# A change to a kernel

A Trainium2 kernel in raw Bass. Each change is traced through the code before it is run; then its result is given, and at the end why.

## The inputs

The reference program's inputs, by name, type and shape:

~~~text
x: float32 [8, 256, 512]
ctx_2048: float32 [8, 256, 512]
L0_xattn_ssm_kernel: float32 [32, 512]
L0_xattn_D: float32 [32]
L0_ffn_gate_w: float32 [16, 512]
L0_ffn_w_gate: float32 [16, 512, 352]
L0_ffn_w_up: float32 [16, 512, 352]
L0_ffn_w_down: float32 [16, 352, 512]
L0_ffn_sw_gate: float32 [512, 704]
L0_ffn_sw_up: float32 [512, 704]
L0_ffn_sw_down: float32 [704, 512]
~~~

## The kernel

This version passes the check below. Parts that the changes do not touch are left out, as marked.

~~~python
import concourse.bass as bass
from concourse import mybir
from contextlib import ExitStack
fp32 = mybir.dt.float32
fp32r = mybir.dt.float32r
bf16 = mybir.dt.bfloat16
int32 = mybir.dt.int32
ALU = mybir.AluOpType
ACT = mybir.ActivationFunctionType
AX = mybir.AxisListType
P = 128
PASSES = ((0, 0), (0, 1), (1, 0))
def wait(eng, sem, value):
    if not (isinstance(value, int) and value <= 0):
        eng.wait_ge(sem, value)
def xattn_moe_kernel(nc, x, ctx, taps, skip, gate_w, w_gate, w_up, w_down, sw_gate, sw_up, sw_down, out):
    B, ROWS, L = x.shape
    H = taps.shape[0]
    HD = ROWS // H
    E, _, I = w_gate.shape
    IS = sw_gate.shape[1]
    CAP, TOPK, EPS = 256, 4, 1e-5
    T = B * ROWS
    LB = L // P
    GH = 4
    GR = GH * HD
    NG = H // GH
    TR = P // B
    TT = GR // TR
    GT = TT * P
    PAIRS = HD * (HD + 1) // 2
    PW = PAIRS * B
    POFF = [B * sum(HD - d for d in range(s)) for s in range(HD + 1)]
    TW = P + L
    SJ = -(-IS // P)
    SK = [min(P, IS - j * P) for j in range(SJ)]
    ORDER = [SJ - 1] + list(range(SJ - 1))
    REST = SK[-1]
    UP = IS + E
    EJ = -(-I // P)
    EK = [min(P, I - j * P) for j in range(EJ)]
    HALVES = CAP // P
    NT = NG * TT
# ... lines 44 to 49 stand in the diff
    xn_g = xn_dram.rearrange("(b g t r) l -> g t r b l", b=B, t=TT, r=TR)
    out_g = out.rearrange("b (g t r) l -> g t r b l", t=TT, r=TR)
    out_rows = out.rearrange("b r l -> (b r) l")
# ... lines 53 to 55 left out
    with es:
        def sem(name):
            return es.enter_context(nc.semaphore(name))
# ... lines 59 to 62 left out
        def place(name, shape, dt):
# ... lines 64 to 67 left out
            t = nc.alloc_sbuf_tensor_at(name, shape, dt, offset=cursor[0])
# ... lines 69 to 100 left out
        sw = place("sw", [P, LB, 2, UP + IS], fp32r)
# ... lines 102 to 110 left out
        sw_raw = place("sw_raw", [P, 2, 2 * IS], fp32)
        cursor[0] = ffn_end
        yo = place("yo", [P, TT, L], fp32)
        x1 = place("x1", [P, 2, TT, L], fp32)
# ... lines 115 to 120 left out
        kT = place("kT", [P, 2, LB, GR * B], fp32)
        spare_end = cursor[0] - LB * GR * B * 4
        qT = place("qT", [P, 2, LB, GR * B], fp32)
        kv = place("kv", [P, 2, LB, PW], fp32)
        kvh = place("kvh", [P, 2, LB, PW], fp32r)
        kvl = place("kvl", [P, 2, LB, PW], fp32r)
        toep = [place(f"toep{n}", [P, 2, L], fp32r) for n in range(2)]
# ... lines 128 to 132 left out
        pad = place("pad", [H, TW], fp32)
        padhl = place("padhl", [H, 2, TW], fp32r)
        skip_t = place("skip_t", [H, 1], fp32)
# ... lines 136 to 162 left out
        raw_d0 = place("raw_d0", [P, EJ, L], fp32)
        xg = [place(f"xg{k}", [P, HALVES, L], fp32) for k in range(2)]
# ... lines 165 to 174 left out
        raw_d = [raw_d0, place("raw_d1", [P, EJ, L], fp32)]
        ew = [ew0, place("ew1", [P, LB, 2, 2 * I], fp32r)]
        assert cursor[0] <= shared_at + LB * 2 * (UP + IS) * 4
        ed = [ed0, place("ed1", [P, EJ, 2, L], fp32r)]
        xgT = [xT, place("xgT1", [P, LB, 2, CAP], fp32r)]
        def raw_down(piece):
            return x1[:, 1, :, :] if piece == LB + 1 else yo[:]
        yb = es.enter_context(nc.psum_tensor("yb", [P, LB, 512], fp32))
        gu = es.enter_context(nc.psum_tensor("gu", [P, 2, 512], fp32))
        mb = es.enter_context(nc.psum_tensor("mb", [P, 2, 512], fp32))
# ... lines 185 to 192 stand in the diff
        xn_out, out_out = sem("xn_out"), sem("out_out")
        raw_in = [sem("raw_in0"), sem("raw_in1")]
        rawd_in = [sem("rawd_in0"), sem("rawd_in1")]
# ... lines 196 to 199 left out
        gate_t, gate_h, gate_l = sem("gate_t"), sem("gate_h"), sem("gate_l")
        sw_h, sw_l = sem("sw_h"), sem("sw_l")
        sw_lp = sem("sw_lp")
        x_pow, t_pow = sem("x_pow"), sem("t_pow")
# ... lines 204 to 210 stand in the diff
        conv_half, d_half = sem("conv_half"), sem("d_half")
        d_mul, d_sum = sem("d_mul"), sem("d_sum")
        o_tr = sem("o_tr")
# ... lines 214 to 227 left out
        xg_zero = sem("xg_zero")
        dec = [sem("dec0"), sem("dec1"), sem("dec2")]
# ... lines 230 to 242 stand in the diff
        block = es.enter_context(nc.Block())
        @block.sync
        def _(sp):
            def load_group(g, parts="cx"):
                for t in range(TT):
                    if "c" in parts:
                        sp.dma_start(c_t[:, t, :], c_g[g, t]).then_inc(ctx_in, 16)
                for t in range(TT):
                    if "x" in parts:
                        sp.dma_start(x_t[:, bass.ds(g % 3, 1), t, :].rearrange("p s l -> p (s l)"),
                                     x_g[g, t]).then_inc(x_in, 16)
            def load_toep(n, k):
# ... lines 255 to 265 stand in the diff
                        sp.dma_start(raw_down(piece)[0:SK[j], h, :], sw_down[j * P:j * P + SK[j], :])\
                            .then_inc(sd_in[(piece - LB) % 2], 16)
                        if j == SJ - 1:
                            sp.dma_start(raw_down(piece)[REST:2 * REST, h, :], sw_down[j * P:IS, :])\
                                .then_inc(sd_in[(piece - LB) % 2], 16)
            def store(dst_g, src, g, done, signal, count):
                for t in range(TT):
                    wait(sp, done, count + t + 1)
                    sp.dma_start(dst_g[g, t], src[:, t, :]).then_inc(signal, 16)
            def steps(g, heads, post, chunk, ahead):
                for hl in range(GH):
                    if heads:
                        n = GH * g + hl
                        if not (isinstance(n, int) and n + 2 >= H):
                            sp.wait_ge(conv, n + 1)
                            load_toep(n + 2, hl % 2)
                    if hl == 0 and post:
                        store(xn_g, xn, g - 1, t_nrm, xn_out, TT * (g - 1))
                    if hl == 0 and chunk:
                        store(out_g, yo, g - 2, dn_ok, out_out, TT * (g - 2))
                    if hl == 1 and ahead:
# ... lines 287 to 326 stand in the diff
            store(xn_g, xn, 0, t_nrm, xn_out, 0)
            sp.wait_ge(x1_ok, TT)
            sp.wait_ge(c_tr, TT * 3)
            load_group(3)
            sp.wait_ge(conv, 7)
            load_toep(8, 0)
            sp.wait_ge(conv, 8)
            load_toep(9, 1)
            steps(2, True, True, True, True)
            with sp.Fori(3, NG - 2) as g:
                steps(g, True, True, True, True)
            steps(NG - 2, True, True, True, False)
            steps(NG - 1, True, True, True, False)
            steps(NG, False, True, True, False)
# ... lines 341 to 347 left out
            sp.wait_ge(conv, H)
# ... lines 349 to 371 left out
        def _(pe):
            def transposes(dst, src):
                for c in range(LB):
                    last = pe.transpose(dst[:, c * P:(c + 1) * P], src(c), ident[:])
# ... lines 376 to 392 stand in the diff
                        rhs = (kvh, kvl)[b]
                        last = pe.matmul(yb[:, lb, 0:PW], toep[s][:, a, d:d + P], rhs[:, s, m, :],
                                         start=(i == 0), stop=(i == len(steps) - 1))
                last.then_inc(conv, 1)
            def prep_ctx(g):
                pe.wait_ge(ctx_in, 32 * g + 32)
                wait(pe, n_l, TT * (g - 1))
                for t in range(TT):
                    wait(pe, q_ev, TT * (g - 1) + t + 1)
                    transposes(mb[:, t, :], lambda c: c_t[:, t, c * P:(c + 1) * P]).then_inc(c_tr, 1)
            def prep_q(g):
                wait(pe, lg_ok, g - 1)
                for t in range(TT):
                    pe.wait_ge(x_nrm, TT * g + t + 1)
                    pe.wait_ge(k_ev, TT * g + t + 1)
                    transposes(mb[:, t, :], lambda c: xq[:, t, (LB - 1 - c) * P:(LB - c) * P]).then_inc(q_tr, 1)
            def mixed_out(g, nq):
                pe.wait_ge(d_sum, GH * (g + 1))
                for t in range(TT):
                    wait(pe, q_ev, TT * nq + t + 1)
                    last = transposes(mb[:, t, :], lambda c: oT[:, LB - 1 - c, t * P:(t + 1) * P])
                    last.then_inc(o_tr, 1)
            def normalised(g):
                for t in range(TT):
                    pe.wait_ge(t_nrm, TT * g + t + 1)
                    pe.wait_ge(x1_ok, TT * g + t + 1)
                    transposes(mb[:, t, :], lambda c: xn[:, t, c * P:(c + 1) * P]).then_inc(n_tr, 1)
            def router_waits(g):
                pe.wait_ge(lgT_ok, g + 1)
                pe.wait_ge(n_l, TT * g + TT)
                if not isinstance(g, int) or g < NG - 1:
                    pe.wait_ge(k_ev, TT * g + TT * 2)
            def router(g):
                at = SK[-1]
# ... lines 427 to 430 left out
            def gate_up(g, i):
                j = ORDER[i]
                if isinstance(g, int) and g == 0 and i == 0:
                    pe.wait_ge(sw_h, LB)
# ... lines 435 to 453 left out
            def down(g, tiles=range(TT)):
                last_chunk = isinstance(g, int) and g == NG - 1
                if isinstance(g, int) and g == 0:
                    pe.wait_ge(sw_h, SW_PIECES)
# ... lines 458 to 475 left out
            def steps(g, prep, post, chunk):
                convolve(GH * g, 0)
                if post:
                    mixed_out(g - 1, g)
                if chunk:
                    down(g - 2)
                if post and chunk:
                    normalised(g - 1)
                convolve(GH * g + 1, 1)
                if post and not chunk:
                    normalised(g - 1)
                if prep:
                    prep_ctx(g + 1)
                if post:
                    gate_up(g - 1, 0)
                    gate_up(g - 1, 1)
                convolve(GH * g + 2, 2)
                if post:
                    router_waits(g - 1)
                    gate_up(g - 1, 2)
                    router(g - 1)
                    gate_up(g - 1, 3)
                if prep:
                    prep_q(g + 1)
                convolve(GH * g + 3, 3)
                if post:
                    gate_up(g - 1, 4)
                    gate_up(g - 1, 5)
# ... lines 504 to 508 left out
            pe.wait_ge(q_ev, TT)
            for c in range(LB):
                last = pe.transpose(mb[:, 0, c * E:(c + 1) * E], gate_rows[:, c * P:(c + 1) * P], ident[0:E, 0:E])
            last.then_inc(gate_t, 1)
            convolve(1, 1)
            pe.wait_ge(gate_h, 1)
# ... lines 515 to 548 left out
            def rows_t(e, k):
                pe.wait_ge(rows_in[k], 16 * HALVES * ((e - k) // 2) + 16 * HALVES if isinstance(e, int)
                           else e * (8 * HALVES) + (16 - 8 * k) * HALVES)
                for h in range(HALVES):
                    wait(pe, g_l, HALVES * e - HALVES + h + 1)
                    transposes(yb[:, h, :], lambda c: xg[k][:, h, c * P:(c + 1) * P]).then_inc(g_tr, 1)
# ... lines 555 to 608 left out
                unit(e, e % 2, True, True)
            unit(E - 2, 0, True, False)
            last_unit(E - 1, 1)
# ... lines 612 to 622 stand in the diff
                    for h in range(2):
                        j = 2 * (piece - LB) + h
                        m = SK[j] if j < SJ - 1 else 2 * REST
                        last = act.activation(sd[0:m, j, 0, :], raw_down(piece)[0:m, h, :], ACT.Copy)
                    last.then_inc(sw_h, 1)
            def norm(dst, src, t, rs, nb, signal):
                act.activation(dst, src, ACT.Identity, bias=nb[:, t:t + 1], scale=rs[:, t:t + 1]).then_inc(signal, 1)
            def norm_q(g, tiles=range(TT)):
                act.wait_ge(x_rs, g + 1)
                for t in tiles:
                    wait(act, q_tr, TT * (g - 1) + t + 1)
                    norm(xq[:, t, ::-1], x_t[:, bass.ds(g % 3, 1), t, :].rearrange("p s l -> p (s l)"), t,
                         xrs, xnb, x_nrm)
            def norm_tokens(g):
# ... lines 637 to 639 left out
                for t in range(TT):
                    norm(xn[:, t, :], x1[:, bass.ds(g % 2, 1), t, :].rearrange("p s l -> p (s l)"), t,
                         trs, tnb, t_nrm)
            def evacuate(dst, g, arrived, signal, free, free_at):
                for t in range(TT):
                    act.wait_ge(arrived, TT * g + t + 1)
                    wait(act, free, free_at)
# ... lines 647 to 657 stand in the diff
                act.wait_ge(gu_mm, SJ * g + i + 1)
                wait(act, mid_ok, SJ * g + max(i - 1, 0))
                act.activation(sil[0:m, i % 2, :], gu[0:m, i % 2, 0:GT], ACT.Silu).then_inc(sil_ok, 1)
                if i == 0:
                    wait(act, lg_tr, g)
                    act.activation(lgT[m:m + E, :], gu[m:m + E, 0, 0:GT], ACT.Copy).then_inc(lgT_ok, 1)
            def round_mid(g, i):
# ... lines 665 to 668 left out
                act.activation(midh[0:m, j, :], mid[0:m, i % 2, :], ACT.Copy).then_inc(mid_h, 1)
            def round_tokens(g):
                for t in range(TT):
                    act.wait_ge(n_tr, TT * g + t + 1)
                    wait(act, gu_mm, SJ * g)
                    act.activation(xT[:, :, 0, t * P:(t + 1) * P], mb[:, t, :].rearrange("p (c k) -> p c k", c=LB),
                                   ACT.Copy).then_inc(n_h, 1)
            def keep_scores(g):
                act.wait_ge(lg_tr, g + 1)
                act.activation(logits[:, bass.ds(g, 1), :].rearrange("p a e -> p (a e)"), mb[:, 1, 0:TT * E],
                               ACT.Copy).then_inc(lg_ok, 1)
# ... lines 680 to 683 left out
            def steps(g, prep, post, extra=()):
                for piece in extra[0:1]:
                    split_shared(piece)
                early = isinstance(g, int) and g == 1
                if not early:
                    round_kv(GH * g + 2, 0)
                if post:
                    norm_tokens(g - 1)
# ... lines 692 to 701 stand in the diff
                    split_shared(piece)
                if not early:
                    round_kv(GH * g + 3, 1)
                if prep:
                    evacuate(kT, g + 1, c_tr, k_ev, kv_m, GH * g - 1)
                if post:
# ... lines 708 to 710 left out
                if early:
                    round_kv(GH * g + 3, 1)
                if prep and not early:
                    round_kv(GH * g + 4, 0)
                if prep:
                    norm_q(g + 1)
                if post:
                    keep_scores(g - 1)
                for piece in extra[2:3]:
                    if piece:
                        split_shared(piece)
                if post:
                    for i in range(2, 4):
                        silu(g - 1, i)
                        round_mid(g - 1, i)
                        if early and i == 2:
                            round_kv(GH * g + 4, 0)
                if prep:
                    evacuate(qT, g + 1, q_tr, q_ev, d_mul, GH * g)
                    round_kv(GH * g + 5, 1)
                for piece in extra[3:4]:
                    split_shared(piece)
                if post:
                    for i in range(4, 6):
# ... lines 735 to 746 stand in the diff
                steps(g, True, True)
            steps(NG - 1, False, True)
            norm_tokens(NG - 1)
# ... lines 750 to 753 left out
            def split_w(e, k, c):
                act.wait_ge(raw_in[k], 32 * ((e - k) // 2) + 32 if isinstance(e, int) else e * 16 + (32 - 16 * k))
                wait(act, e_mm, EJ * e - EJ)
                act.activation(ew[k][:, c, 0, :], raw_w[k][:, c, :], ACT.Copy).then_inc(ew_h, 1)
            def split_d(e, k):
                act.wait_ge(rawd_in[k], 32 * ((e - k) // 2) + 32 if isinstance(e, int) else e * 16 + (32 - 16 * k))
                wait(act, e_dn, HALVES * e - HALVES)
                act.activation(ed[k][:, 0:2, 0, :], raw_d[k][:, 0:2, :], ACT.Copy)
                act.activation(ed[k][0:EK[2], 2, 0, :], raw_d[k][0:EK[2], 2, :], ACT.Copy).then_inc(ed_h, 1)
            def weigh(e, k):
                if isinstance(e, int) and e == 0:
# ... lines 765 to 767 left out
                for h in range(HALVES):
                    act.wait_ge(e_dn, HALVES * e + h + 1)
                    wait(act, added, 16 * HALVES * (e - 1))
                    act.activation(weighed[k][:, h, :], mb[:, h, :], ACT.Copy, scale=slot_wts[:, e, h:h + 1]).then_inc(e_ok, 1)
            def round_rows(e, k):
                for h in range(HALVES):
                    act.wait_ge(g_tr, HALVES * e + h + 1)
                    wait(act, e_mm, EJ * e - EJ)
                    act.activation(xgT[k][:, :, 0, h * P:(h + 1) * P],
                                   yb[:, h, :].rearrange("p (c n) -> p c n", c=LB), ACT.Copy).then_inc(g_h, 1)
# ... lines 778 to 782 left out
            def e_round(e, k, j):
# ... lines 784 to 786 left out
                act.activation(midh[0:m, EJ * k + j, :], mid[0:m, s, :], ACT.Copy).then_inc(e_midh, 1)
# ... lines 788 to 831 left out
        def _(pool):
# ... lines 833 to 837 left out
            pool.memset(pad[:], 0.0).then_inc(pad_ok, 1)
# ... lines 839 to 843 left out
            const(pool.iota(colmod_i[:], [[0, TR], [1, B]], base=0, channel_multiplier=0))
# ... lines 845 to 849 left out
            def inverse(rs, nb, ve, nm, steps, ready, count, used, signal):
                pool.wait_ge(ready, count)
                wait(pool, used, TT * (count - 1))
                pool.tensor_tensor(rs[:], ve[:], half_neg[:], ALU.pow).then_inc(steps, 1)
                pool.wait_ge(steps, count)
                pool.tensor_tensor(nb[:], nm[:], rs[:], ALU.mult).then_inc(signal, 1)
            def inverse_x(g):
                inverse(xrs, xnb, xve, xnm, x_pow, x_stat, g + 1, x_nrm, x_rs)
            def inverse_t(g):
                inverse(trs, tnb, tve, tnm, t_pow, t_stat, g + 1, t_nrm, t_rs)
# ... lines 860 to 870 stand in the diff
                    last = pool.tensor_tensor(kv[:, s, :, POFF[d]:POFF[d] + w], src[:, :, 0:w],
# ... lines 872 to 879 stand in the diff
            def low_mid(g, i):
                j = ORDER[i]
# ... lines 882 to 884 left out
                pool.tensor_tensor(midl[0:m, j, :], mid[0:m, i % 2, :], midh[0:m, j, :].bitcast(fp32), ALU.subtract)\
                    .then_inc(mid_l, 1)
# ... lines 887 to 893 stand in the diff
                if chunk:
# ... lines 895 to 910 stand in the diff
                    low_mid(g - 1, 1)
                if prep:
                    inverse_x(g + 1)
                    if post and not chunk:
                        pairs(GH * g + 4, g + 1, 0)
                    low_kv(GH * g + 4, 0)
                    pairs(GH * g + 5, g + 1, 1)
                if post:
                    low_mid(g - 1, 2)
# ... lines 920 to 929 stand in the diff
                steps(g, True, True, True)
            steps(NG - 1, False, True, True)
            low_mid(NG - 2, 4)
            low_mid(NG - 2, 5)
            inverse_t(NG - 1)
            pool.wait_ge(conv, H)
# ... lines 936 to 941 left out
            def gather(e, k):
# ... lines 943 to 946 left out
                for h in range(HALVES):
                    pool.indirect_dma_start(xg[k][:, h, :], None, xn_dram,
                                            bass.IndirectOffsetOnAxis(slot_rows[:, e, h:h + 1], 0),
                                            bounds_check=T - 1, oob_is_err=False).then_inc(rows_in[k], 16)
            def scatter(e, k):
# ... lines 952 to 954 left out
                for h in range(HALVES):
# ... lines 956 to 959 left out
                    pool.indirect_dma_start(out_rows, bass.IndirectOffsetOnAxis(slot_rows[:, e, h:h + 1], 0),
                                            weighed[k][:, h, :], None, bounds_check=T - 1, oob_is_err=False,
                                            compute_op=ALU.add).then_inc(added, 16)
# ... lines 963 to 980 left out
        def _(dve):
            links = [0]
            def link(ins):
                links[0] += 1
# ... lines 985 to 995 stand in the diff
                    for h in range(2):
                        j = 2 * (piece - LB) + h
                        last = dve.tensor_tensor(sd[0:SK[j], j, 1, :], raw_down(piece)[0:SK[j], h, :],
                                                 sd[0:SK[j], j, 0, :].bitcast(fp32), ALU.subtract)
                    last.then_inc(sw_l, 1)
            def stats(tile, st, mv, ve, nm, signal):
# ... lines 1002 to 1007 left out
                dve.tensor_scalar(nm[:], mv[:, :, 0:1].rearrange("p t a -> p (t a)"), -1.0, None, ALU.mult)
                dve.tensor_scalar(ve[:], mv[:, :, 1:2].rearrange("p t a -> p (t a)"), EPS, None, ALU.add)\
                    .then_inc(signal, 1)
            def x_tile(g, t):
                return x_t[:, bass.ds(g % 3, 1), t, :].rearrange("p s l -> p (s l)")
            def x1_tile(g, t):
                return x1[:, bass.ds(g % 2, 1), t, :].rearrange("p s l -> p (s l)")
# ... lines 1015 to 1019 left out
            def multiply(n, g, hl):
                s = hl % 2
                dve.wait_ge(conv_half if by_halves(n) else conv, n + 1)
                dve.wait_ge(q_ev, TT * g + TT)
                wait(dve, d_sum, n - 1)
                q = qT[:, bass.ds(g % 2, 1), :, hl * HD * B:(hl + 1) * HD * B].rearrange("p s c w -> p (s c) w")
                def blocks(lo, hi):
                    for d in range(HD):
                        w = (HD - d) * B
                        last = dve.tensor_tensor(prod[:, s, lo:hi, d * B:HD * B, d],
                                                 yb[:, lo:hi, POFF[d]:POFF[d] + w], q[:, lo:hi, 0:w], ALU.mult)
                        if d:
                            last = dve.tensor_tensor(prod[:, s, lo:hi, 0:w, HD - d],
                                                     yb[:, lo:hi, POFF[d]:POFF[d] + w], q[:, lo:hi, d * B:HD * B],
                                                     ALU.mult)
                    return last
                if by_halves(n):
                    blocks(0, LB // 2).then_inc(d_half, 1)
                    dve.wait_ge(conv, n + 1)
                    blocks(LB // 2, LB).then_inc(d_mul, 1)
                else:
                    blocks(0, LB).then_inc(d_mul, 1)
            def add_up(n, g, hl):
                s = hl % 2
                dve.wait_ge(d_mul, n + 1)
                wait(dve, o_tr, TT * g)
                dve.tensor_reduce(oT[:, :, hl * HD * B:(hl + 1) * HD * B],
# ... lines 1047 to 1052 stand in the diff
                    dve.tensor_tensor(x1_tile(g, t), mb[:, t, ::-1], x_tile(g, t), ALU.add).then_inc(x1_ok, 1)
                dve.wait_ge(x1_ok, TT * g + TT)
                wait(dve, t_rs, g)
                dve.tensor_copy(carrier_d[:, 0:1], carrier_d[:, 1:2])
                stats(lambda t: x1_tile(g, t), tstat, tmv, tve, tnm, t_stat)
            def low_tokens(g):
                for t in range(TT):
# ... lines 1060 to 1062 left out
                    dve.tensor_tensor(xT[:, :, 1, cols], mb[:, t, :].rearrange("p (c n) -> p c n", c=LB),
                                      xT[:, :, 0, cols].bitcast(fp32), ALU.subtract).then_inc(n_l, 1)
            def middle(g, i):
# ... lines 1066 to 1071 left out
                dve.tensor_tensor(mid[0:m, i % 2, :], sil[0:m, i % 2, :], gu[0:m, i % 2, GT:2 * GT], ALU.mult)\
                    .then_inc(mid_ok, 1)
            def low_rest(g):
                dve.wait_ge(mid_h, SJ * g + 1)
                wait(dve, dn_mm, TT * g)
                dve.tensor_tensor(midh[REST:2 * REST, SJ - 1, :], mid[0:REST, 0, :],
                                  midh[0:REST, SJ - 1, :].bitcast(fp32), ALU.subtract).then_inc(rest_l, 1)
            def chunk_sum(g, tiles=range(TT)):
                for t in tiles:
                    dve.wait_ge(dn_mm, TT * g + t + 1)
                    wait(dve, out_out, 16 * TT * g)
                    dve.tensor_tensor(yo[:, t, :], gu[:, t, :], x1_tile(g, t), ALU.add).then_inc(dn_ok, 1)
# ... lines 1084 to 1087 left out
            def scores(i):
                tiles = ROUND[i]
                dve.wait_ge(lg_ok, tiles.stop // TT)
                src = logits[:].rearrange("p g (t e) -> p (g t) e", e=E)[:, tiles, :]
                link(dve.tensor_reduce(r_max[:, tiles], src, AX.X, ALU.max))
                dve.tensor_tensor(rep[:, tiles, 0:E], src,
                                  r_max[:, tiles].unsqueeze(2).broadcast_to([P, width(tiles), E]),
                                  ALU.subtract).then_inc(rt, 1)
            def start_round_one():
                dve.wait_ge(c_tr, TT * NG)
                dve.wait_ge(q_tr, TT * NG)
                dve.wait_ge(kv_m, GH * (NG - 1) - 1)
# ... lines 1100 to 1151 left out
            def places():
# ... lines 1153 to 1161 left out
                link(dve.scalar_tensor_tensor(out=in_half[:, 1, :], in0=rank[:], scalar=float(CAP), in1=wtmp[:],
                                              op0=ALU.is_lt, op1=ALU.mult))
            def values(first, last):
                cols = slice(first * NT, last * NT)
                for h in range(HALVES):
                    end = dve.tensor_tensor(VH[:, cols, h, :], V[:, cols, :],
                                            in_half[:, h, cols].unsqueeze(2)
                                            .broadcast_to([P, cols.stop - cols.start, 6]), ALU.mult)
                link(end)
            def steps(g, prep, post, chunk, extra=()):
                if chunk:
                    add_x(g - 1)
                if not prep:
                    start_round_one()
                multiply(GH * g, g, 0)
                if post and not chunk:
                    add_x(g - 1)
                if chunk:
                    chunk_sum(g - 2, [0])
                add_up(GH * g, g, 0)
                if chunk:
                    chunk_sum(g - 2, [1])
                if isinstance(g, int) and g == 0:
# ... lines 1185 to 1196 stand in the diff
                        middle(g - 1, 2 * hl - 2)
                    add_up(GH * g + hl, g, hl)
                    if post and hl == 1:
# ... lines 1200 to 1206 stand in the diff
                            split_shared(piece)
                    if not prep and hl == 1:
                        softmax(0)
                        find(0)
            dve.memset(carrier_d[:], 0.0)
# ... lines 1212 to 1230 stand in the diff
            link(dve.tensor_copy(row_f[:], row_i[:]))
            dve.tensor_scalar(later_row[:], col_i[:], row_f[:, 0:1], None, ALU.is_gt)
# ... lines 1233 to 1240 stand in the diff
                steps(g, True, True, True)
            steps(NG - 1, False, True, True)
            add_x(NG - 1)
# ... lines 1244 to 1249 left out
            def one_hot(e):
                wait(dve, sl_mm, e)
                places_e = rank_in[:, bass.ds(e * NT, NT)]
                dve.tensor_tensor(onehot[:], iota_c[:].unsqueeze(1).broadcast_to([P, NT, P]),
                                  places_e.unsqueeze(2).broadcast_to([P, NT, P]), ALU.is_equal).then_inc(oh_ok, 1)
            def decode(e, k):
                dve.wait_ge(sl_mm, e + 1)
                wait(dve, dec[2], e)
                dve.tensor_copy(slot_f[:], yb[:, 2, 0:6 * HALVES].rearrange("p (h c) -> p h c", c=6))\
# ... lines 1259 to 1261 left out
                dve.scalar_tensor_tensor(out=slot_a[:], in0=col(0), scalar=float(ROWS), in1=col(1),
                                         op0=ALU.mult, op1=ALU.add).then_inc(dec[0], 1)
                dve.tensor_reduce(slot_wts[:, e, :], slot_f[:, :, 3:6], AX.X, ALU.add)
                dve.wait_ge(dec[0], e + 1)
                dve.scalar_tensor_tensor(out=slot_b[:], in0=col(2), scalar=-FAR, in1=slot_a[:],
                                         op0=ALU.mult, op1=ALU.add).then_inc(dec[1], 1)
                dve.wait_ge(dec[1], e + 1)
                dve.tensor_scalar(slot_rows[:, e, :], slot_b[:], FAR, None, ALU.add).then_inc(sl_ok, 1)
                dve.engine_nop().then_inc(dec[2], 1)
            def low_w(e, k, c):
                dve.wait_ge(ew_h, LB * e + c + 1)
                wait(dve, e_mm, EJ * e - EJ)
                dve.tensor_tensor(ew[k][:, c, 1, :], raw_w[k][:, c, :], ew[k][:, c, 0, :].bitcast(fp32),
                                  ALU.subtract).then_inc(ew_l, 1)
            def low_rows(e, k):
                for h in range(HALVES):
# ... lines 1278 to 1280 left out
                    dve.tensor_tensor(xgT[k][:, :, 1, cols], yb[:, h, :].rearrange("p (c n) -> p c n", c=LB),
                                      xgT[k][:, :, 0, cols].bitcast(fp32), ALU.subtract).then_inc(g_l, 1)
# ... lines 1283 to 1289 left out
            def e_low(e, k, j):
# ... lines 1291 to 1293 left out
                dve.tensor_tensor(midl[0:m, EJ * k + j, :], mid[0:m, s, :],
                                   midh[0:m, EJ * k + j, :].bitcast(fp32), ALU.subtract).then_inc(e_midl, 1)
            def low_d(e, k):
# ... lines 1297 to 1300 left out
                dve.tensor_tensor(ed[k][0:EK[2], 2, 1, :], raw_d[k][0:EK[2], 2, :],
                                   ed[k][0:EK[2], 2, 0, :].bitcast(fp32), ALU.subtract).then_inc(ed_l, 1)
# ... lines 1303 to 1387 left out
~~~

## The check

Each version is built for the chip and then run in the instruction-level simulator with its race detector on. The run must end, and the outputs must be finite and agree with the reference within bounds. A version can fail by a data race, a semaphore race, a deadlock, NaN or inf, wrong values, a read of memory that it has not written, or a refusal by the build. The simulator fills memory that was never written with NaN and refuses most reads of bytes that still belong to an earlier tile.

## Change 1, to the kernel above

~~~diff
--- before.py
+++ after.py
@@ -44,6 +44,7 @@
     TE = NT * E
     FAR = float(1 << 20)
     toep_dram = nc.dram_tensor("toeplitz_taps", [H, 2, TW], fp32).ap()
+    first_dram = nc.dram_tensor("first_taps", [GH, TW], fp32).ap()
     xn_dram = nc.dram_tensor("normalised_tokens", [T, L], fp32).ap()
     x_g = x.rearrange("b (g t r) l -> g t r b l", t=TT, r=TR)
     c_g = ctx.rearrange("b (g t r) l -> g t r b l", t=TT, r=TR)
@@ -185,8 +186,10 @@
         weighed = [yo, xn]
         egu = [gu[:, 0, :], gu[:, 1, :], yb[:, 3, :]]
         taps_in, taps_out = sem("taps_in"), sem("taps_out")
+        pad_whole, first_out = sem("pad_whole"), sem("first_out")
+        first_in = [sem(f"first_in{n}") for n in range(GH)]
         gate_in = sem("gate_in")
-        swraw_in = [sem("swraw_in0"), sem("swraw_in1")]
+        swraw_in = [sem(f"swraw_in{piece}") for piece in range(LB)]
         sd_in = [sem("sd_in0"), sem("sd_in1")]
         ctx_in, x_in = sem("ctx_in"), sem("x_in")
         toep_in = [sem("toep_in0"), sem("toep_in1")]
@@ -204,7 +207,7 @@
         x_stat, x_rs, x_nrm = sem("x_stat"), sem("x_rs"), sem("x_nrm")
         c_tr, q_tr = sem("c_tr"), sem("q_tr")
         k_ev, q_ev = sem("k_ev"), sem("q_ev")
-        kv0_m, kv0_l = sem("kv0_m"), sem("kv0_l")
+        kv0_m = sem("kv0_m")
         kv_m, kv_l = sem("kv_m"), sem("kv_l")
         kv_h = sem("kv_h")
         conv = sem("conv")
@@ -230,13 +233,19 @@
         carried = [sem("carried0"), sem("carried1")]
         N_CONST = 9
         SW_PIECES = LB + SJ // 2
-        POOL_PIECES = (0, 3)
+        POOL_PIECES = (0, 1, 2)
         DVE_PIECES = [p for p in range(SW_PIECES) if p not in POOL_PIECES]
         def low_done(eng, piece):
             if piece in POOL_PIECES:
                 eng.wait_ge(sw_lp, POOL_PIECES.index(piece) + 1)
             else:
                 eng.wait_ge(sw_l, DVE_PIECES.index(piece) + 1)
+        def raw_shared(piece):
+            if piece == 2:
+                return x1[:].rearrange("p a t l -> p (a t l)")[:, 0:2 * IS]
+            return sw_raw[:, piece % 2 if piece < 2 else 0, :]
+        def whole(n):
+            return isinstance(n, int) and n < GH
         def by_halves(n):
             return isinstance(n, int) and n < GH
         ROUND = [slice(0, TT * (NG - 2)), slice(TT * (NG - 2), NT)]
@@ -255,11 +264,15 @@
                 h = toep_dram[n]
                 src = bass.AP(h.tensor, h.offset, [[1, P], [TW, 2], [1, L]])
                 sp.dma_start(toep[k][:].bitcast(fp32), src).then_inc(toep_in[k], 16)
+            def load_first(n):
+                h = first_dram[n]
+                src = bass.AP(h.tensor, h.offset, [[1, P], [1, L]])
+                sp.dma_start(toep[n % 2][:, n // 2, :].bitcast(fp32), src).then_inc(first_in[n], 16)
             def load_shared(piece):
                 if piece < LB:
                     rows = slice(piece * P, (piece + 1) * P)
-                    sp.dma_start(sw_raw[:, piece % 2, 0:IS], sw_gate[rows, :]).then_inc(swraw_in[piece % 2], 16)
-                    sp.dma_start(sw_raw[:, piece % 2, IS:2 * IS], sw_up[rows, :]).then_inc(swraw_in[piece % 2], 16)
+                    sp.dma_start(raw_shared(piece)[:, 0:IS], sw_gate[rows, :]).then_inc(swraw_in[piece], 16)
+                    sp.dma_start(raw_shared(piece)[:, IS:2 * IS], sw_up[rows, :]).then_inc(swraw_in[piece], 16)
                 else:
                     for h in range(2):
                         j = 2 * (piece - LB) + h
@@ -287,40 +300,45 @@
                         wait(sp, x1_ok, TT * g)
                         wait(sp, c_tr, TT * (g + 2))
                         load_group(g + 2)
-            load_group(0, parts="c")
             sp.dma_start(tap_rows[:], taps).then_inc(taps_in, 16)
             sp.dma_start(skip_t[:], skip.rearrange("(h a) -> h a", a=1)).then_inc(taps_in, 16)
+            load_group(0, parts="c")
             load_group(0, parts="x")
             sp.dma_start(gate_rows[:], gate_w).then_inc(gate_in, 16)
+            sp.wait_ge(pad_whole, 1)
+            sp.dma_start(first_dram, pad[0:GH, :]).then_inc(first_out, 16)
             sp.wait_ge(taps_hl, 1)
             sp.dma_start(toep_dram, padhl[:].bitcast(fp32)).then_inc(taps_out, 16)
-            sp.wait_ge(taps_out, 16)
-            load_toep(0, 0)
-            load_toep(1, 1)
+            sp.wait_ge(first_out, 16)
+            load_first(0)
+            load_first(1)
             sp.wait_ge(c_tr, TT)
             load_group(1)
             load_shared(0)
+            load_first(2)
+            load_first(3)
             load_shared(1)
+            load_shared(2)
             def load_split_slot(piece):
                 sp.wait_ge(sw_h, piece - 1)
                 low_done(sp, piece - 2)
                 load_shared(piece)
-            sp.wait_ge(conv, 1)
-            load_toep(2, 0)
-            sp.wait_ge(conv, 2)
-            load_toep(3, 1)
-            load_split_slot(2)
+            sp.wait_ge(sw_h, 1)
+            low_done(sp, 0)
+            load_shared(3)
             sp.wait_ge(conv, 3)
+            sp.wait_ge(taps_out, 16)
             load_toep(4, 0)
             sp.wait_ge(c_tr, TT * 2)
             load_group(2)
             sp.wait_ge(conv, 4)
             load_toep(5, 1)
             load_shared(LB)
-            load_shared(LB + 1)
-            load_split_slot(3)
             sp.wait_ge(conv, 5)
             load_toep(6, 0)
+            sp.wait_ge(sw_h, 3)
+            low_done(sp, 2)
+            load_shared(LB + 1)
             load_split_slot(LB + 2)
             sp.wait_ge(conv, 6)
             load_toep(7, 1)
@@ -376,17 +394,28 @@
                 return last
             def convolve(n, hl):
                 s = hl % 2
-                pe.wait_ge(kv_h, n + 1)
-                if isinstance(n, int) and n == 0:
-                    pe.wait_ge(kv0_l, 1)
+                if whole(n):
+                    if n == 0:
+                        pe.wait_ge(kv0_m, 2)
+                    else:
+                        pe.wait_ge(kv_m, n)
+                    pe.wait_ge(first_in[n], 16)
                 else:
-                    pe.wait_ge(kv_l, n)
-                pe.wait_ge(toep_in[s], 16 * ((n - s) // 2 + 1) if isinstance(n, int) else n * 8 + (16 - 8 * s))
+                    pe.wait_ge(kv_h, n + 1 - GH)
+                    pe.wait_ge(kv_l, n + 1 - GH)
+                    pe.wait_ge(toep_in[s], 16 * ((n - GH - s) // 2 + 1) if isinstance(n, int)
+                               else n * 8 - (8 * GH - 16 + 8 * s))
                 wait(pe, d_half if by_halves(n) else d_mul, n)
                 for lb in range(LB):
                     if by_halves(n) and lb == LB // 2:
                         last.then_inc(conv_half, 1)
                         wait(pe, d_mul, n)
+                    if whole(n):
+                        for m in range(lb + 1):
+                            d = (LB - 1 - lb + m) * P
+                            last = pe.matmul(yb[:, lb, 0:PW], toep[s][:, n // 2, d:d + P].bitcast(fp32),
+                                             kv[:, s, m, :], start=(m == 0), stop=(m == lb))
+                        continue
                     steps = [(m, a, b) for m in range(lb + 1) for a, b in PASSES]
                     for i, (m, a, b) in enumerate(steps):
                         d = (LB - 1 - lb + m) * P
@@ -612,11 +641,11 @@
         @block.scalar
         def _(act):
             def split_shared(piece):
-                s = piece % 2
                 if piece < LB:
-                    act.wait_ge(swraw_in[s], 32 * (piece // 2 + 1))
-                    act.activation(sw[:, piece, 0, 0:IS], sw_raw[:, s, 0:IS], ACT.Copy)
-                    act.activation(sw[:, piece, 0, UP:UP + IS], sw_raw[:, s, IS:2 * IS], ACT.Copy).then_inc(sw_h, 1)
+                    act.wait_ge(swraw_in[piece], 32)
+                    raw = raw_shared(piece)
+                    act.activation(sw[:, piece, 0, 0:IS], raw[:, 0:IS], ACT.Copy)
+                    act.activation(sw[:, piece, 0, UP:UP + IS], raw[:, IS:2 * IS], ACT.Copy).then_inc(sw_h, 1)
                 else:
                     act.wait_ge(sd_in[(piece - LB) % 2], 32 * ((piece - LB) // 2 + 1)
                                 + (16 if piece == SW_PIECES - 1 else 0))
@@ -647,11 +676,9 @@
                     tile = dst[:, bass.ds(g % 2, 1), :, t * P:(t + 1) * P].rearrange("p s c w -> p (s c) w")
                     act.activation(tile, mb[:, t, :].rearrange("p (c w) -> p c w", c=LB), ACT.Copy).then_inc(signal, 1)
             def round_kv(n, s):
-                if isinstance(n, int) and n == 0:
-                    act.wait_ge(kv0_m, 1)
-                else:
-                    act.wait_ge(kv_m, n)
-                wait(act, conv, n - 1)
+                act.wait_ge(kv_m, n)
+                if not whole(n - 2):
+                    act.wait_ge(conv, n - 1)
                 act.activation(kvh[:, s, :, :], kv[:, s, :, :], ACT.Copy).then_inc(kv_h, 1)
             def silu(g, i):
                 m = SK[ORDER[i]]
@@ -692,10 +719,6 @@
                     round_tokens(g - 1)
                 if early:
                     round_kv(GH * g + 2, 0)
-                if isinstance(g, int) and g == 0:
-                    act.wait_ge(gate_t, 1)
-                    act.activation(sw[:, :, 0, IS:UP], mb[:, 0, 0:LB * E].rearrange("p (c e) -> p c e", c=LB),
-                                   ACT.Copy).then_inc(gate_h, 1)
                 if not prep:
                     exponents(0)
                 for piece in extra[1:2]:
@@ -735,12 +758,20 @@
                         silu(g - 1, i)
                         round_mid(g - 1, i)
             evacuate(kT, 0, c_tr, k_ev, c_tr, 0)
-            norm_q(0, [0])
-            round_kv(0, 0)
-            norm_q(0, [1])
+            norm_q(0)
             evacuate(qT, 0, q_tr, q_ev, q_tr, 0)
-            round_kv(1, 1)
-            steps(0, True, False, (0, 1, 2, 3))
+            split_shared(0)
+            act.wait_ge(gate_t, 1)
+            act.activation(sw[:, :, 0, IS:UP], mb[:, 0, 0:LB * E].rearrange("p (c e) -> p c e", c=LB),
+                           ACT.Copy).then_inc(gate_h, 1)
+            split_shared(1)
+            split_shared(2)
+            evacuate(kT, 1, c_tr, k_ev, kv_m, 0)
+            norm_q(1)
+            round_kv(GH, 0)
+            split_shared(3)
+            evacuate(qT, 1, q_tr, q_ev, d_mul, 0)
+            round_kv(GH + 1, 1)
             steps(1, True, True, (4, 5, None, 6))
             steps(2, True, True)
             with act.Fori(3, NG - 1) as g:
@@ -860,11 +891,11 @@
             def pairs(n, g, hl):
                 s = hl % 2
                 pool.wait_ge(k_ev, TT * g + TT)
-                wait(pool, kv_h, n - 1)
-                if isinstance(n, int) and n == 2:
-                    pool.wait_ge(kv0_l, 1)
+                if whole(n - 2):
+                    wait(pool, conv, n - 1)
                 else:
-                    wait(pool, kv_l, n - 2)
+                    pool.wait_ge(kv_h, n - 1 - GH)
+                    pool.wait_ge(kv_l, n - 1 - GH)
                 src = kT[:, bass.ds(g % 2, 1), :, hl * HD * B:(hl + 1) * HD * B].rearrange("p s c w -> p (s c) w")
                 for d in range(HD):
                     w = (HD - d) * B
@@ -872,8 +903,9 @@
                                               src[:, :, d * B:HD * B], ALU.mult)
                 last.then_inc(kv_m, 1)
             def low_kv(n, s):
-                pool.wait_ge(kv_h, n + 1)
-                wait(pool, conv, n - 1)
+                pool.wait_ge(kv_h, n + 1 - GH)
+                if not whole(n - 2):
+                    pool.wait_ge(conv, n - 1)
                 pool.wait_ge(kv_m, n)
                 pool.tensor_tensor(kvl[:, s, :, :], kv[:, s, :, :], kvh[:, s, :, :].bitcast(fp32), ALU.subtract)\
                     .then_inc(kv_l, 1)
@@ -887,7 +919,7 @@
             def split_shared(piece):
                 pool.wait_ge(sw_h, piece + 1)
                 for to, at in ((0, 0), (UP, IS)):
-                    last = pool.tensor_tensor(sw[:, piece, 1, to:to + IS], sw_raw[:, piece % 2, at:at + IS],
+                    last = pool.tensor_tensor(sw[:, piece, 1, to:to + IS], raw_shared(piece)[:, at:at + IS],
                                               sw[:, piece, 0, to:to + IS].bitcast(fp32), ALU.subtract)
                 last.then_inc(sw_lp, 1)
             def steps(g, prep, post, chunk):
@@ -895,16 +927,14 @@
                     low_mid(g - 2, 4)
                     low_mid(g - 2, 5)
                 if post and not chunk:
-                    split_shared(3)
                     inverse_t(g - 1)
+                    split_shared(2)
                 pairs(GH * g + 2, g, 2)
                 if post and chunk:
                     inverse_t(g - 1)
                 low_kv(GH * g + 2, 0)
                 pairs(GH * g + 3, g, 3)
                 low_kv(GH * g + 3, 1)
-                if isinstance(g, int) and g == 0:
-                    split_shared(0)
                 if prep and not (post and not chunk):
                     pairs(GH * g + 4, g + 1, 0)
                 if post:
@@ -920,10 +950,23 @@
                     low_mid(g - 1, 3)
                 if prep:
                     low_kv(GH * g + 5, 1)
+            pool.wait_ge(k_ev, TT)
+            for d in range(3, HD):
+                w = (HD - d) * B
+                last = pool.tensor_tensor(kv[:, 0, :, POFF[d]:POFF[d] + w], kT[:, 0, :, 0:w],
+                                          kT[:, 0, :, d * B:HD * B], ALU.mult)
+            last.then_inc(kv0_m, 1)
             inverse_x(0)
             pairs(1, 0, 1)
-            low_kv(1, 1)
-            steps(0, True, False, False)
+            pairs(2, 0, 2)
+            split_shared(0)
+            pairs(3, 0, 3)
+            inverse_x(1)
+            pairs(GH, 1, 0)
+            low_kv(GH, 0)
+            split_shared(1)
+            pairs(GH + 1, 1, 1)
+            low_kv(GH + 1, 1)
             steps(1, True, True, False)
             steps(2, True, True, True)
             with pool.Fori(3, NG - 1) as g:
@@ -985,11 +1028,10 @@
                 ins.then_inc(chain, 1)
                 dve.wait_ge(chain, links[0])
             def split_shared(piece):
-                s = piece % 2
                 dve.wait_ge(sw_h, piece + 1)
                 if piece < LB:
                     for to, at in ((0, 0), (UP, IS)):
-                        last = dve.tensor_tensor(sw[:, piece, 1, to:to + IS], sw_raw[:, s, at:at + IS],
+                        last = dve.tensor_tensor(sw[:, piece, 1, to:to + IS], raw_shared(piece)[:, at:at + IS],
                                                  sw[:, piece, 0, to:to + IS].bitcast(fp32), ALU.subtract)
                     last.then_inc(sw_l, 1)
                 else:
@@ -1047,6 +1089,8 @@
                                   prod[:, s, :, :, :], AX.X, ALU.add)\
                     .then_inc(d_sum, 1)
             def add_x(g):
+                if isinstance(g, int) and g == 0:
+                    low_done(dve, 2)
                 for t in range(TT):
                     dve.wait_ge(o_tr, TT * g + t + 1)
                     wait(dve, dn_ok, TT * (g - 1))
@@ -1185,12 +1229,13 @@
                     dve.wait_ge(gate_h, 1)
                     dve.tensor_tensor(sw[:, :, 1, IS:UP], mb[:, 0, 0:LB * E].rearrange("p (c e) -> p c e", c=LB),
                                       sw[:, :, 0, IS:UP].bitcast(fp32), ALU.subtract).then_inc(gate_l, 1)
+                if post and not chunk:
+                    split_shared(3)
                 if post:
                     low_tokens(g - 1)
                 for piece in extra[0:1]:
                     if piece:
                         split_shared(piece)
-                stats_at = 2 if isinstance(g, int) and g == 0 else 1
                 for hl in range(1, GH):
                     multiply(GH * g + hl, g, hl)
                     if post:
@@ -1200,7 +1245,7 @@
                         low_rest(g - 1)
                     if post:
                         middle(g - 1, 2 * hl - 1)
-                    if prep and hl == stats_at:
+                    if prep and hl == 1:
                         prep_stats(g + 1)
                     for piece in extra[hl:hl + 1]:
                         if piece:
@@ -1212,19 +1257,17 @@
             dve.wait_ge(taps_in, 32)
             dve.wait_ge(pad_ok, 1)
             link(dve.tensor_copy(pad[:, 0:L], tap_rows[:, ::-1]))
-            link(dve.tensor_tensor(pad[:, L - 1:L], pad[:, L - 1:L], skip_t[:], ALU.add))
+            dve.tensor_tensor(pad[:, L - 1:L], pad[:, L - 1:L], skip_t[:], ALU.add).then_inc(pad_whole, 1)
+            dve.wait_ge(pad_whole, 1)
             link(dve.tensor_copy(padhl[:, 0, :], pad[:]))
             dve.tensor_tensor(padhl[:, 1, :], pad[:], padhl[:, 0, :].bitcast(fp32), ALU.subtract).then_inc(taps_hl, 1)
             prep_stats(0)
             dve.wait_ge(k_ev, TT)
-            for d in range(HD):
+            for d in range(3):
                 w = (HD - d) * B
                 last = dve.tensor_tensor(kv[:, 0, :, POFF[d]:POFF[d] + w], kT[:, 0, :, 0:w],
                                          kT[:, 0, :, d * B:HD * B], ALU.mult)
             last.then_inc(kv0_m, 1)
-            dve.wait_ge(kv_h, 1)
-            dve.tensor_tensor(kvl[:, 0, :, :], kv[:, 0, :, :], kvh[:, 0, :, :].bitcast(fp32), ALU.subtract)\
-                .then_inc(kv0_l, 1)
             dve.wait_ge(consts, N_CONST)
             dve.tensor_scalar(row_i[:, 1:2], row_i[:, 0:1], B - 1, None, ALU.bitwise_and)
             link(dve.tensor_scalar(row_i[:, 2:3], row_i[:, 0:1], B.bit_length() - 1, None, ALU.logical_shift_right))
@@ -1233,8 +1276,9 @@
             dve.tensor_scalar(earlier_b[:], colmod_i[:], row_f[:, 1:2], None, ALU.is_gt)
             link(dve.tensor_scalar(same_b[:], colmod_i[:], row_f[:, 1:2], None, ALU.is_equal))
             link(dve.tensor_tensor(before_in_b[:], same_b[:], later_row[:], ALU.mult))
-            steps(0, True, False, False, (None, None, None, 1))
-            split_shared(2)
+            dve.wait_ge(first_out, 16)
+            dve.wait_ge(taps_out, 16)
+            steps(0, True, False, False)
             steps(1, True, True, False, (4, 5, None, 6))
             steps(2, True, True, True)
             with dve.Fori(3, NG - 1) as g:
~~~

### Trace

1. The hunks, in order.
 - `first_dram` [GH, TW] in DRAM; semaphores `pad_whole`, `first_out`, four `first_in`; one `swraw_in` per piece; `kv0_l` removed.
 - `POOL_PIECES = (0, 1, 2)`, and `raw_shared(2)` placed in `x1`.
 - sync: `load_first` into slots of `toep`, a new order of the shared loads, and toep loads starting at n = 4.
 - PE: heads 0 to 3 as one fp32 pass over `kv`, with new counts for `kv_h`, `kv_l`, `toep_in`.
 - ACT: `split_shared`, `round_kv`, and group 0 written out by hand.
 - Pool: `pairs` and `low_kv` counts, part of kv 0, group 0 written out, and `split_shared(2)` in `steps(1)` after `inverse_t`.
 - DVE: `low_done(dve, 2)` in `add_x(0)`, `split_shared(3)` in `steps(1)`, stats moved, `pad_whole`, only d 0 to 2 of kv 0.

2. Shapes. `mb[:, t, :]` holds LB*P = 512 columns, so LB = 4 and L = 512. `gate_up` runs i = 0..5, so SJ = 6 and SW_PIECES = 7. `GT = TT * P` doubled fills a 512-column bank, so TT = 2. `x1` has 2*2*512 = 2048 fp32 per partition. `raw_shared(2)` takes 2*IS, and IS is at most 768 with SJ = 6, so it fits within 1536.

3. First taps. `pad[0:GH, :]` is stored after `pad_whole` reaches 1, which fires on the skip addition. `load_first(n)` reads offsets up to 127 + 511 = 638 in a row of TW = 640, inside it. Targets: n=0 is toep0 slot 0, n=1 toep1 slot 0, n=2 toep0 slot 1, n=3 toep1 slot 1, all disjoint. The reads follow `sp.wait_ge(first_out, 16)`, which is the full DMA count. Closed.

4. Is a toep slot reloaded early? `load_toep(4, 0)` overwrites both slots of toep0, used by heads 0 and 2, after `conv` reaches 3. `load_toep(5, 1)` follows `conv` at 4. Both close. The PE count for n=4 is 16*((0)//2+1) = 16 and for n=5 it is 16. In the loop, n=12 gives 96-16 = 80, against the fifth load of slot 0 (4, 6, 8, 10, 12), which is 80. For n=13, 104-24 = 80 also agrees.

5. kv counts. Head 0 needs `kv0_m` at 2: DVE gives one after d 0 to 2 and Pool one after d 3 and up, and the wait needs both. Head n in 1..3 needs `kv_m` at n, given by `pairs(n)`. `pairs(2)` and `pairs(3)` wait for `conv` at 1 and 2 before reusing the slots; `pairs(4)` waits for 3 and `pairs(5)` for 4. `pairs(6)` waits `kv_h` and `kv_l` at 1, the rounding of head 4. PE head 4 waits 1 and 1. The offset by GH is consistent.

6. Operands of the new matmul: `toep[...].bitcast(fp32)` and fp32 `kv`, both in SBUF, output `yb` in PSUM with start at m = 0 and stop at m = lb. Both sides are fp32. Nothing illegal appears.

7. Does group 0 run through? Pool: kv 0 part, `inverse_x(0)`, pairs 1 and 2, `split_shared(0)` on `sw_h` at 1. ACT reaches its `split_shared(0)` after the qT evacuation. Sync loads piece 0 after `c_tr` at 2, which PE gives in the group 0 context transposes. Piece 3 is loaded after `sw_h` at 1 and `sw_lp` at 1, both given by piece 0. `inverse_x(1)` needs `x_stat` at 2, which DVE gives in `steps(0)` at hl = 1, needing `conv` at 2, and heads 0 and 1 need only earlier Pool work. `pairs(4)` needs `k_ev` at 4, from `evacuate(kT, 1, ...)` on ACT, which follows `split_shared(2)`; its input is loaded without a further wait. No cycle in the printed part; PE lines 504 to 508 and 515 onward are partly left out.

8. Pool before `steps(1)`: which splits have run? The printed prologue has `split_shared(0)` and `split_shared(1)` only, and the old `steps(0)` call is removed. `sw_lp` stands at 2.

9. Who reaches `sw_lp` 3? `steps(1, True, True, False)` on Pool has, with post and not chunk:
 `inverse_t(g - 1)`
 `split_shared(2)`
 With g = 1, `inverse_t(0)` calls `inverse(..., t_stat, g + 1, ...)`, whose first line is `pool.wait_ge(ready, count)`, that is `t_stat` at 1. Only after it passes does the third increment of `sw_lp` come.

10. Who gives `t_stat`? The printed giver is `add_x`, which ends with `stats(lambda t: x1_tile(g, t), tstat, tmv, tve, tnm, t_stat)`. DVE's `steps(1, True, True, False)` calls `add_x(0)` after `multiply(4, 1, 0)`. Its new first line for g = 0 is `low_done(dve, 2)`. Piece 2 is in `POOL_PIECES` at index 2, so this is `dve.wait_ge(sw_lp, 3)`.

11. Could another order free it? DVE holds at `sw_lp` 3, which Pool gives only after `t_stat` 1, which DVE gives only after that wait. Each engine has its own instruction stream and executes its waits in its program order. g is the Python integer 1 in both calls and 0 in `add_x`, so the branch is taken. The printed increments of `sw_lp` are all in Pool's `split_shared`. The cycle is closed on every schedule. ACT's `norm_tokens(0)` and sync's `low_done(sp, 2)` before `load_shared(LB + 1)` would be held with it.

12. Remaining places. Does `add_x(0)` need that wait? `raw_shared(2)` covers all of x1 slot 0, so the wait does protect Pool's read; the trouble is its position against `inverse_t(0)`. `sw_raw` shares space in a way that the left-out lines 102 to 110 decide: `cursor[0] = ffn_end` follows it. Piece 3's low half now runs on DVE after `add_x(0)` instead of on Pool before `inverse_t(0)`, so an overlap with `xT` could race with ACT's `round_tokens(0)`. That cannot be settled, and it lies beyond the point where both engines stop, because `round_tokens(0)` needs `t_nrm` from ACT after the statistics.

13. Weighing. The counts for toep, kv and first taps close. The certain fault is the circular wait of steps 9 to 11: DVE in `add_x(0)` on `sw_lp` 3 and Pool in `inverse_t(0)` on `t_stat` 1. The possible overlap of `sw_raw` comes later and is unproven. An earlier race in the new group 0 prologue is not shown by any printed line. The forecast is that the run stops in group 1 with instructions waiting on each other.

Verdict before the run: it deadlocks (chance of passing: 3 in 100).

### Result

The version failed with a semaphore race.

~~~text
SemaphoreRace: SP (I-161) increments semaphore 116:x_in from 32 to 48 and is not ordered after DVE (I-6801)'s wait for it >= 32, which can be met by SP (I-148) (incremented it to 16), SP (I-149) (incremented it to 32) and also by SP (I-149) (incremented it to 32) and this update: on hardware the wait may pass after either.
~~~

## Trying a fix

The first x load of `load_group(1)` (I-161, 32 to 48) races with DVE's wait for `x_in` at 32, likely in `prep_stats(0)`, which I-148 and I-149 should meet. `c_tr` at TT needs only context. Formerly SP also waited for `taps_out`, whose H-row store follows the x loads and likely covers their rings; the change waits there for `first_out`, a store of only GH = 4 rows, so at most four engines, and postpones `taps_out`. SP must order its increments after both counted loads: waiting for `x_in` at 32 does so directly and keeps the shortened tap path. `load_group(2)` likely stays ordered through `first_in[2]` and `conv` at 3. Steps 9 to 11 also prove a later deadlock: Pool must run `split_shared(2)` before `inverse_t(0)`.

~~~diff
--- before.py
+++ after.py
@@ -314,4 +314,5 @@
             load_first(1)
             sp.wait_ge(c_tr, TT)
+            sp.wait_ge(x_in, 32)
             load_group(1)
             load_shared(0)
@@ -928,6 +929,6 @@
                     low_mid(g - 2, 5)
                 if post and not chunk:
+                    split_shared(2)
                     inverse_t(g - 1)
-                    split_shared(2)
                 pairs(GH * g + 2, g, 2)
                 if post and chunk:
~~~

Both x loads are issued before SP's new wait, so it can be met, and every later `x_in` increment follows the two that DVE counts. Pool's `split_shared(2)` needs only `sw_h` at 3, given in ACT's prologue, so `sw_lp` reaches 3 before `add_x(0)` needs it. The remaining risk is piece 3: DVE reads `sw_raw` after `t_stat`, and a left-out overlap could race with token rounding. Passing is somewhat more likely than not. Chance of passing: 64 in 100.

The patched version passed the check.

The run confirms both edits together, neither alone; it was not run on a chip. The patch cures the race, but also holds group 1's context loads, which need no `x_in`. "SP must order its increments after both counted loads" is too strict: order after DVE's wait serves too. The place of that wait was a guess at left-out lines, and the rings of `taps_out` were a guess too. The feared `sw_raw` race was not reported.

## Why change 1 failed

An increment that a wait did not count is safe when ordered after the wait or after the increments that it counted; the message reports that I-161's had neither order. By the Trainium skill's DMA page, a semaphore write lands after earlier writes of its own engine only, so the wait for `taps_out`, which the change moved behind `conv` at 3, likely protected by its spread over engines. The page adds that early completions can fill a shared count: a chip could take statistics from x bytes that have not landed.

The trace in hindsight. Step 7 missed the race. It followed "Sync loads piece 0 after `c_tr` at 2" past `load_group(1)` and never asked what orders the `x_in` increments there. Step 1 passed over the exchange of `sp.wait_ge(taps_out, 16)` for `first_out` at that place, and step 13 then held that no printed line shows an earlier race in the prologue.

The circular wait of steps 9 to 11 holds on the printed lines: DVE at `sw_lp` 3, Pool at `t_stat` 1. It lies in group 1, and the race was reported in the prologue first, so no run showed it. Calling it the first failure was the error in ranking.

To carry over. When waits are exchanged or reordered, check for each later increment of a counting semaphore that it is ordered, directly or through other waits, after the earlier threshold's wait or after the increments which that wait counted; the completion of another DMA of the same queue, issued without a wait for the earlier writes, vouches for them only on the engines which post its increment.
